# A change to a kernel

A Trainium2 kernel in raw Bass. Each change is traced through the code before it is run; then its result is given, and at the end why.

## The inputs

From the reference program:

~~~python
kernel_name = 'mk_decoder_preln_d2_seqx_r8_1dfb91'
~~~

The reference program's inputs, by name, type and shape:

~~~text
x: float32 [8, 128, 128]
ctx_1024: float32 [8, 128, 128]
mask_Bx1xSxS2_ik1: int32 [8, 1, 128, 128]
L0_attn_W_in: float32 [128, 128]
L0_attn_W_val: float32 [128, 128]
L0_attn_W_q: float32 [128, 128]
L0_attn_W_mix: float32 [4, 128]
L0_attn_W_rout: float32 [128, 128]
L0_attn_W_up: float32 [128, 128]
L0_attn_W_gate: float32 [128, 128]
L0_attn_W_down: float32 [128, 128]
L0_attn_logit_decay: float32 [4, 32]
L0_attn_initial_state: float32 [4, 32]
L0_xattn_Wq: float32 [128, 128]
L0_xattn_bq: float32 [128]
L0_xattn_Wk: float32 [128, 128]
L0_xattn_bk: float32 [128]
L0_xattn_Wv: float32 [128, 128]
L0_xattn_bv: float32 [128]
L0_xattn_Wo: float32 [128, 128]
L0_xattn_bo: float32 [128]
L0_ffn_router_w: float32 [16, 128]
L0_ffn_bias: float32 [16]
L0_ffn_gate_w: float32 [16, 128, 128]
L0_ffn_up_w: float32 [16, 128, 128]
L0_ffn_down_w: float32 [16, 128, 128]
L0_ffn_sh_gate_w: float32 [128, 256]
L0_ffn_sh_up_w: float32 [128, 256]
L0_ffn_sh_down_w: float32 [256, 128]
L1_attn_lt_w_in: float32 [384, 128]
L1_attn_lt_b_in: float32 [384]
L1_attn_lt_w_out: float32 [128, 128]
L1_attn_lt_b_out: float32 [128]
L1_attn_st_w_in: float32 [384, 128]
L1_attn_st_b_in: float32 [384]
L1_attn_st_w_out: float32 [128, 128]
L1_attn_st_b_out: float32 [128]
L1_attn_protos: float32 [8, 128]
L1_attn_fus_w: float32 [128, 256]
L1_attn_fus_b: float32 [128]
L1_ffn_centroids: float32 [8, 128]
L1_ffn_W1: float32 [8, 128, 512]
L1_ffn_b1: float32 [8, 512]
L1_ffn_W2: float32 [8, 512, 128]
L1_ffn_b2: float32 [8, 128]
~~~

## The kernel

This version passes the check below. Parts that the changes do not touch are left out, as marked.

~~~python
from contextlib import ExitStack
import concourse.bass as bass
from concourse import mybir
F32 = mybir.dt.float32
F16 = mybir.dt.float16
BF16 = mybir.dt.bfloat16
I32 = mybir.dt.int32
ALU = mybir.AluOpType
ACT = mybir.ActivationFunctionType
X = mybir.AxisListType.X
B, S, D = 8, 128, 128
H, HD = 16, 8
# ... lines 13 to 25 left out
SEGS = 8
# ... lines 27 to 30 left out
        self.kind, self.i, self.n, self.norm = kind, i, n, norm
def one(ap):
    return ap.rearrange("p a n -> p (a n)")
def program(nc, A, out):
    ctx = ExitStack()
    with ctx:
# ... lines 37 to 42 left out
        x_all = sb("x_all", [128, B, D])
        xn = sb("xn", [128, B, D])
        xnT_all = sb("xnT_all", [128, B * S])
        xnT = sb("xnT", [128, 2 * S])
# ... lines 47 to 54 left out
        ones_f = sb("ones_f", [128, 128], F16)
# ... lines 56 to 58 left out
        wa = sb("wa", [128, 7 * D + NS])
        decay_in = sb("decay_in", [128, 2])
        wb = sb("wb", [128, 6 * D])
        wd = sb("wd", [128, 10 * D + SEGS])
# ... lines 63 to 68 left out
        b2_sb = sb("b2_sb", [E1, D])
        wg = sb("wg", [128, B * S])
        cand = sb("cand", [128, B * S])
        local_gate = sb("local_gate", [128, B * S])
        states = sb("states", [128, B * S])
# ... lines 74 to 76 left out
        ctxT = sb("ctxT", [128, 2, 2, S])
        ctx_tok = sb("ctx_tok", [128, 2, 2, D])
        mask_in = sb("mask_in", [128, 2, 2, S], I32)
        qkv = sb("qkv", [128, 2, 3 * D])
        rope_c = sb("rope_c", [128, 2, 2 * D])
        rope_s = sb("rope_s", [128, 2, 2 * D])
# ... lines 83 to 87 left out
        qkT = sb("qkT", [128, 3, 8, S], F16)
        mix_rep = qkT[:, 0:2, :, :].rearrange("p s a b -> p (s a b)").bitcast(F32).rearrange("p (b d) -> p b d", b=B)
        qmT = sb("qmT", [128, 2, G, S], F16)
# ... lines 91 to 94 left out
        weighted_sb = sb("weighted_sb", [128, 2, 2, S])
        num_sum = sb("num_sum", [128, 2, 2, S])
        inv_sum = sb("inv_sum", [128, 2, S])
        aoT = sb("aoT", [128, 3, 2, S])
        longT = sb("longT", [128, 2, S])
        short = sb("short", [128, 2, D])
        shortT = sb("shortT", [128, 2, S])
        lone = sb("lone", [128, 2, 2, 2])
        lone_x = sb("lone_x", [128, 2, 2, D])
        seg_m = sb("seg_m", [128, 2, 4])
        seg_c = sb("seg_c", [128, 2, SEGS])
        onehot = sb("onehot", [128, 2, SEGS], F16)
# ... lines 107 to 109 left out
        masked = sb("masked", [128, 2, S])
        mask_any = sb("mask_any", [128, 2, 2])
        mask_b = sb("mask_b", [128, 2, 2, S], BF16)
# ... lines 113 to 132 left out
        gatesT = sb("gatesT", [E1, B * S])
        xT_hi = sb("xT_hi", [128, B * S], F16)
        xT_lo = sb("xT_lo", [128, B * S], F16)
# ... lines 136 to 142 left out
        w1 = sb("w1", [128, 2, 2 * 512 + FC1])
        w1_hi = sb("w1_hi", [128, 2, 2 * 512], F16)
        w1_lo = sb("w1_lo", [128, 2, 2 * 512], F16)
        hid, hid_hi, hid_lo = (a[:, :, :, :].rearrange("p s h (c t) -> p s (h c) t", c=2) for a in (probs, p_hi, p_lo))
        sc = [pb("sc0", 1024), pb("sc1", 1024)]
        bk4, bk5, bk6, bk7 = (pb(f"bk{n}", 512) for n in (4, 5, 6, 7))
        bk7h = bk7[:, :].bitcast(F16)
        bank_a, bank_b = sc[0][:, 0:512], sc[0][:, 512:1024]
        bank_c, bank_d = sc[1][:, 0:512], sc[1][:, 512:1024]
# ... lines 152 to 157 stand in the diff
        ld_ctx_t, ld_ctx, ld_mask = ([sem(f"{n}_{k}") for k in "ab"] for n in ("ld_ctx_t", "ld_ctx", "ld_mask"))
        wait_held, wait_held_p = sem("wait_held"), sem("wait_held_p")
        ld_w0 = [sem("ld_w0a"), sem("ld_w0b"), sem("ld_w0c")]
        ld_w1 = [sem("ld_w1a"), sem("ld_w1b")]
        stored = sem("stored")
        ready, made = sem("ready"), sem("made")
        ln_stats, ln_step, xn_done, xnT_ps, xnT_sb, x_done, x_end = (
            sem(n) for n in ("ln_stats", "ln_step", "xn_done", "xnT_ps", "xnT_sb", "x_done", "x_end"))
# ... lines 166 to 169 left out
        qk_ps, v_ps, rope_m, rope_rd, qkv_sb, v_sb = (
            sem(n) for n in ("qk_ps", "v_ps", "rope_m", "rope_rd", "qkv_sb", "v_sb"))
# ... lines 172 to 177 left out
        (d_seg_ps, d_onehot, d_bits_m, d_bits, d_cnt_ps, d_long, d_short_ps, d_lx, d_short, d_shT_ps,
         d_shT, e_mask, e_q, e_any) = (
            sem(n) for n in ("d_seg_ps", "d_onehot", "d_bits_m", "d_bits", "d_cnt_ps", "d_long",
                             "d_short_ps", "d_lx", "d_short", "d_shT_ps", "d_shT", "e_mask", "e_q", "e_any"))
# ... lines 182 to 186 left out
        f_whi, f_wlo, f_h, f_gelu, f_hi_d, f_hi_a, f_lo, f_y, f_acc = (
# ... lines 188 to 196 left out
        KIND = {"cross": 0, "long": 0, "segment": 1, "given": 2}
        OUT_B = 4
        OUT_D = 6
        def cross(i):
            return Pair("cross", i, 2 * i, i)
        def long(j):
            return Pair("long", j, UNITS_D + 4 * j, j)
        def segment(j):
            return Pair("segment", j, UNITS_D + 2 + 4 * j, None)
        def given(j):
            return Pair("given", j, UNITS_D + 2 * B + 2 * j, B // 2 + j)
        def slot_of(p):
            return 2 if p.kind == "given" and p.i % 2 == 0 else 0
# ... lines 210 to 215 left out
        def rows_of(p):
            return bk6[:, 256:512] if p.kind == "long" and p.i == 0 else bk5[:, 0:256]
        def stacks_of(p):
            return (q_seg, k_seg, SPLIT_ROWS + BITS) if p.kind == "segment" else (q_stack, k_stack, SPLIT_ROWS)
        def parts(p, s):
            if p.kind == "given":
                return xn[:, slot_of(p) + s, :], ctx_tok[:, p.i % 2, s, :], ctx_tok[:, p.i % 2, s, :]
            return qkv[:, s, 0:D], qkv[:, s, D:2 * D], qkv[:, s, 2 * D:]
# ... lines 224 to 229 left out
        def attention_de(stage):
            n = B // 2
            order = [pair(j) for j in range(n) for pair in (long, segment)] + [given(j) for j in range(n)]
            count = len(order)
            at = lambda t: order[t] if 0 <= t < count else None
            for t in range(count + 2):
                r, p, q, done = at(t), at(t - 1), at(t - 2), at(t - 3)
                nxt = at(t + 1)
                stage(r, p, q, nxt=nxt if nxt and nxt.kind != "segment" else None,
                      late=done if done and done.kind == "segment" else None,
# ... lines 240 to 246 left out
        def _(sp):
            for h in range(2):
                half = slice(HALF * h, HALF * (h + 1))
# ... lines 250 to 256 left out
            sp.dma_start(wd[:, :], A["wd"]).then_inc(ld_wb, 16)
# ... lines 258 to 277 left out
            with sp.Fori(1, E0ALL // DEPTH) as p:
                for slot in range(DEPTH):
                    sp.wait_ge(c_whi, DEPTH * (p - 1) + slot + 1)
                    sp.wait_ge(c_wlo, DEPTH * (p - 1) + slot + 1)
                    sp.dma_start(w0[:, slot, :], A["w0"][bass.ds(DEPTH * p + slot, 1)].rearrange("a d n -> (a d) n"))\
                      .then_inc(ld_w0[slot], 16)
# ... lines 284 to 288 left out
            for e in range(2):
                sp.dma_start(w1[:, e, :], A["w1"][e]).then_inc(ld_w1[e], 16)
            for n in range(UNITS_D, given(0).n):
                move_weighted(n)
            for i in range(2, B // 2):
                sp.wait_ge(u_vpad, given(i - 2).n + 2)
                sp.wait_ge(e_any, 3 * (i - 2) + 1)
                load_pair(i)
                for n in range(given(i - 2).n, given(i - 1).n):
                    move_weighted(n)
            for n in range(given(B // 2 - 2).n, given(B // 2 - 1).n + 2):
                move_weighted(n)
            with sp.Fori(1, E1 // 2) as p:
                for slot in range(2):
                    sp.wait_ge(f_wlo, 2 * p - 1 + slot)
                    sp.wait_ge(f_gelu, 16 * p + 8 * slot - 8)
                    sp.dma_start(w1[:, slot, :], A["w1"][bass.ds(2 * p + slot, 1)].rearrange("a d n -> (a d) n"))\
                      .then_inc(ld_w1[slot], 16)
# ... lines 307 to 310 left out
        def _(pool):
# ... lines 312 to 320 left out
            pool.memset(ones_f[:, :], 1.0).then_inc(ready, 1)
# ... lines 322 to 337 left out
            pool.wait_ge(ready, 3)
            for s in range(2):
                pool.memset(own(s, 1), 1.0)
            pool.memset(k_stack[:, :, :].rearrange("p s (h c) -> p s h c", c=SLOT)[:, :, :, 24:26], MAX_SCALE)\
                .then_inc(ready, 1)
            def weights_low(e, slot):
# ... lines 344 to 353 stand in the diff
                _, _, v = parts(p, s)
                if p.kind == "cross":
                    pool.wait_ge(v_sb, n + 1)
                elif p.kind == "given":
                    pool.wait_ge(ld_ctx[p.i % 2], 16 * (p.i // 2) + 16)
                else:
# ... lines 360 to 364 left out
            def split_high(p, s):
# ... lines 366 to 373 left out
                elif p.kind == "given":
# ... lines 375 to 378 left out
                if n >= 2:
                    back = 2 if p.kind == "cross" or p.kind == "given" and p.i or n < UNITS_D + 2 else 4
# ... lines 381 to 391 left out
            def split_low(r, s):
# ... lines 393 to 397 left out
                pool.tensor_tensor(qs[:, :, 16:24], heads(qq), qs[:, :, 0:8], ALU.subtract)
                pool.tensor_tensor(ks[:, :, 8:16], heads(kk), ks[:, :, 0:8], ALU.subtract).then_inc(u_lo, 1)
            def stage(r, p, q, nxt=None, late=None, ahead=None, last=None):
                if p:
                    copy_values(p, 0)
                if r:
                    if r.kind == "segment":
# ... lines 405 to 408 left out
                    copy_values(p, 1)
                if ahead:
                    rsqrt(ahead, 4, at=4)
                if nxt and nxt.kind != "given":
                    rsqrt((LN_B if nxt.kind == "cross" else LN_D) + nxt.norm, 2)
# ... lines 414 to 419 stand in the diff
                    pool.wait_ge(e_any, 3 * nxt.i + 3)
                    pool.tensor_tensor(rstd_any[:, at:at + 2], rstd[:, at:at + 2], mask_any[:, :, 1], ALU.mult)\
# ... lines 422 to 429 stand in the diff
                pool.wait_ge(c_ghi, n + 1)
                pool.tensor_tensor(gated_lo[:, k % DEPTH, :], gated[:, k % DEPTH, :], gated_hi[:, k % DEPTH, :],
                                   ALU.subtract).then_inc(c_glo, 1)
            rsqrt(LN_C + 1, 4)
            pool.wait_ge(xn_done, XN_C + B)
# ... lines 435 to 450 left out
            weights1_low(2, 0)
            with pool.Fori(1, E1 // 2 - 1) as p:
                for k in range(2):
                    weights1_low(2 * p + k + 1, (k + 1) % 2)
            weights1_low(E1 - 1, 1)
        @block.scalar
        def _(act):
# ... lines 458 to 460 left out
            def evac_parts(ffn, h):
                t, bank = slice(h * 512, (h + 1) * 512), (bk5, bk6)[h][:, :]
# ... lines 463 to 465 left out
            evac_xT(xnT_all[:, 0:512], bk4[:, :], 1)
            evac_xT(xnT_all[:, 512:1024], bk5[:, :], 2)
# ... lines 468 to 474 left out
            for k, (dst, banks) in enumerate(((cand, (bank_c, bank_d)), (local_gate, (bk4[:, :], bk5[:, :])))):
# ... lines 476 to 482 left out
            def weights_high(e, count, slot):
                act.wait_ge(ld_w0[slot], 16 * count)
# ... lines 485 to 487 left out
                act.activation(w0_hi[:, slot, :], w0[:, slot, :], ACT.Copy).then_inc(c_whi, 1)
            def weights1_high(e, count, slot):
                act.wait_ge(ld_w1[slot], 16 * count)
                if not (isinstance(e, int) and e < 2):
                    act.wait_ge(f_y, 2 * e - 2)
                act.activation(w1_hi[:, slot, :], w1[:, slot, 0:1024], ACT.Copy).then_inc(f_whi, 1)
# ... lines 494 to 496 left out
            def values_in(r, s):
# ... lines 498 to 500 left out
                act.activation(qkv[:, s, 2 * D:], bk6[:, 384:512], ACT.Copy).then_inc(v_sb, 1)
            def inputs(r, s):
                act.wait_ge(u_vpad, r.n - 1 + s)
                act.wait_ge(qk_ps, r.n + s + 1)
                act.activation(qkv[:, s, :], bk5[:, 0:384], ACT.Copy).then_inc(qkv_sb, 1)
# ... lines 506 to 518 left out
            def stage(r, p, q, nxt=None, late=None, ahead=None, last=None):
# ... lines 520 to 522 left out
                if late:
                    act.wait_ge(d_short_ps, late.i + 1)
                    act.activation(longT[:, :, :].rearrange("p s t -> p (s t)"), bk4[:, 0:256], ACT.Identity,
                                   bias=lt_bo[:, 0:1]).then_inc(d_long, 1)
                if r and r.kind in ("cross", "long"):
                    evac_xT(xnT[:, :], rows_of(r), (XT_B if r.kind == "cross" else XT_D) + r.i + 1)
# ... lines 529 to 534 left out
                if r and r.kind in ("long", "segment"):
# ... lines 536 to 542 left out
                if late:
                    act.wait_ge(d_shT_ps, late.i + 1)
                    act.activation(shortT[:, :, :].rearrange("p s t -> p (s t)"), bk4[:, 0:256], ACT.Copy)\
                       .then_inc(d_shT, 1)
# ... lines 547 to 550 left out
                if r:
# ... lines 552 to 554 left out
                        stacks(r.n, 0)
                    if r.kind == "cross" and not p:
                        values_in(r, 1)
                    if r.kind in ("long", "segment"):
                        inputs(r, 1)
                if p:
# ... lines 561 to 568 stand in the diff
                    router_exp(last, 0)
            def router_exp(ffn, h):
                some = sg[:, HALF * h:HALF * (h + 1), 0:{LN_C: E0, LN_F: E1}[ffn]]
                act.wait_ge(r_low, ROUTED[ffn] + h + 1)
                act.activation(some, some, ACT.Exp, scale=-1.0).then_inc(r_exp, 1)
            attention_b(stage)
# ... lines 575 to 606 left out
            def gelu(n, k):
                for fc in range(FC1):
                    act.wait_ge(f_h, 4 * n + fc + 1)
                    act.activation(hid[:, k % 2, fc, :], (bank_a, bank_b, bank_c, bank_d)[fc], ACT.Gelu,
                                   bias=w1[:, k // 2, 1024 + fc:1025 + fc]).then_inc(f_gelu, 1)
# ... lines 612 to 615 left out
            for k in range(4):
                if k == 3:
                    weights1_high(2, 2, 0)
# ... lines 619 to 628 left out
            with act.Fori(1, E1 // 2 - 1) as p:
                for k in range(4):
                    if k % 2 == 1:
                        weights1_high(2 * p + k // 2 + 1, p + 1 + k // 2, (k // 2 + 1) % 2)
                    gelu(4 * p + k, k)
                    hidden_high(4 * p + k, k)
            for k in range(4):
                if k == 1:
                    weights1_high(E1 - 1, E1 // 2, 1)
# ... lines 638 to 640 left out
        def _(pe):
# ... lines 642 to 648 left out
            def run_ahead(count):
                for _ in range(count):
                    pe.matmul(bk7[:, :].rearrange("p (g q) -> p g q", g=G), ones_f[:, :],
                              ones_f[:, :].unsqueeze(1).to_broadcast([128, G, S]), start=True, stop=True)
# ... lines 653 to 655 left out
            transposes(bk4[:, :], 0, 4)
            run_ahead(3)
            transposes(bk5[:, :], 4, 4, at=4)
            run_ahead(2)
            pe.wait_ge(ld_wa, 32)
            W = {name: wa[:, k * D:(k + 1) * D] for k, name in
                 enumerate(("in", "val", "gate", "q", "up", "rout", "down"))}
            pe.wait_ge(xnT_sb, 2)
            for b in range(B):
                mm = pe.matmul(bk6[:, NS * b:NS * b + NS], xnT_all[:, b * S:(b + 1) * S], wa[:, 7 * D:],
# ... lines 666 to 670 left out
            for k, (bank, name) in enumerate(((bank_a, "in"), (bank_b, "in"), (bank_c, "val"), (bank_d, "val"),
                                              (bk4[:, :], "gate"), (bk5[:, :], "gate"))):
# ... lines 673 to 683 left out
            def stack_T(p, s):
# ... lines 685 to 688 left out
                if s == 0 and p.kind == "segment":
# ... lines 690 to 697 left out
            def mask_pass(dst, mask, swap):
                wide = dst.rearrange("p (g q) -> p g q", g=G)
                if swap:
                    pe.matmul(wide, mask, ident_b[:, :].unsqueeze(1).to_broadcast([128, G, S]), start=True, stop=True)
                else:
                    pe.matmul(wide, ident_b[:, :], mask.unsqueeze(1).to_broadcast([128, G, S]), start=True, stop=True)
            def heads(p, s, half, rows, stationary, moving, swap):
                mask = p.kind == "given"
# ... lines 706 to 708 left out
                for g in range(G):
                    for jj in range(2):
                        r = slice(32 * (2 * half + jj), 32 * (2 * half + jj) + rows)
# ... lines 712 to 715 left out
            def scores(p, s, half):
                n = p.n + s
                rows = SPLIT_ROWS + BITS if p.kind == "segment" else SPLIT_ROWS
                pe.wait_ge(u_qkT, n + 1)
                if n == 0 and half == 0:
                    pe.wait_ge(x_done, 2)
                if p.kind == "given":
# ... lines 723 to 736 left out
            def stack_maxima(p, s, following):
                n, q_all = p.n + s, stacks_of(p)[0]
                if following:
                    pe.wait_ge(u_qkT, n + 2)
                    for _ in range(4):
                        pe.matmul(bk7[:, 256:512].rearrange("p (g q) -> p g q", g=2), ident_h[:, :],
                                  ident_h[:, :].unsqueeze(1).to_broadcast([128, 2, S]), start=True, stop=True)
# ... lines 744 to 748 left out
            def weigh(n, s, half, r):
# ... lines 750 to 756 left out
                for jj in range(2):
                    for g in range(G):
                        c = slice((jj * G + g) * 128, (jj * G + g + 1) * 128)
# ... lines 760 to 764 left out
            def read_out(h):
# ... lines 766 to 768 left out
                for b in range(HALF):
                    t = slice(h * 512 + b * 128, h * 512 + b * 128 + 128)
                    dst = (bk4, sc[0])[h][:, b * 128:(b + 1) * 128]
# ... lines 772 to 774 left out
            def keep_busy(bank, count):
                for _ in range(count):
                    pe.matmul(bank.rearrange("p (g q) -> p g q", g=G), ident_h[:, :],
                              ident_h[:, :].unsqueeze(1).to_broadcast([128, G, S]), start=True, stop=True)
            def normed(r):
                if r.kind == "cross":
                    if r.i:
                        pe.wait_ge(rope_rd, r.n)
                    transposes(bk5[:, 0:256], XN_B + r.n, 2)
# ... lines 784 to 787 left out
            def inputs(r, s, q):
                if r.kind == "cross":
# ... lines 790 to 794 left out
                    add_bias(bk5[:, :], B_QK, 512)
                    out_q = bk5[:, :].rearrange("p (a b c) -> p a b c", a=2, b=2)
                    for k, lhs in enumerate((xnT[:, s * S:(s + 1) * S], context)):
                        mm = pe.matmul(out_q[:, :, k, :], lhs,
                                       wb[:, 2 * k * D:2 * (k + 1) * D].rearrange("p (a c) -> p a c", a=2),
# ... lines 800 to 806 left out
                    pe.matmul(bk6[:, 384:512], context, wb[:, 4 * D:5 * D], start=False, stop=True,
                              skip_group_check=True).then_inc(v_ps, 1)
                elif r.kind in ("long", "segment"):
                    at, bias = (0, B_LT) if r.kind == "long" else (3, B_ST)
                    pe.wait_ge(xnT_sb, XT_D + r.i + 1)
                    if s == 1 or r.kind == "segment":
                        pe.wait_ge(qkv_sb, r.n + s - UNITS_D)
                    elif r.i == 0:
                        pe.wait_ge(c_acc, 2 * E0ALL)
                    add_bias(bk5[:, 0:384], bias, 384)
                    pe.matmul(bk5[:, 0:384], xnT[:, s * S:(s + 1) * S], wd[:, at * D:(at + 3) * D],
                              start=False, stop=True, skip_group_check=True).then_inc(qk_ps, 1)
# ... lines 819 to 837 stand in the diff
                dst = bk4[:, 256 + 128 * s:384 + 128 * s]
                pe.wait_ge(u_norm, q.n + 1 + s)
                if q.kind == "given":
                    if s == 0:
                        pe.wait_ge(x_done, OUT_D + B // 2)
                        if q.i:
# ... lines 844 to 847 left out
                if q.kind == "cross":
                    if s == 0:
                        pe.wait_ge(x_done, 2 + q.i)
                    add_bias(dst, B_O, 128)
                    mm = pe.matmul(dst, aoT[:, 0, s, :], wb[:, 5 * D:], start=False, stop=True, skip_group_check=True)
                    if s == 1:
                        mm.then_inc(o_ps, 1)
            def late_projection(late, r, s):
# ... lines 856 to 863 stand in the diff
                add_bias(dst, B_STO, 128)
                mm = pe.matmul(dst, aoT[:, 1, s, :], wd[:, 7 * D:8 * D], start=False, stop=True, skip_group_check=True)
                if s == 1:
                    mm.then_inc(d_short_ps, 1)
            def late_transposes(late):
                pe.wait_ge(d_short, late.i + 1)
                pe.wait_ge(d_long, late.i + 1)
# ... lines 871 to 880 stand in the diff
                    pe.matmul(dst, longT[:, s, :], wd[:, 8 * D:9 * D], start=False, stop=False,
                              skip_group_check=True)
                    mm = pe.matmul(dst, shortT[:, s, :], wd[:, 9 * D:10 * D], start=False, stop=True,
                                   skip_group_check=True)
                mm.then_inc(o_ps, 1)
            def logits(ffn, h):
                bank, weights, width = (bk4, bk5)[h], *{LN_C: (r_w[:, 0:E0], E0), LN_F: (r_w[:, E0:], E1)}[ffn]
                pe.wait_ge(xnT_sb, XT_OF[ffn] + h + 1)
                if h == 0:
                    if ffn == LN_C:
                        pe.wait_ge(x_done, 1 + B // 2)
                    else:
                        pe.wait_ge(x_end, B // 2 - 1)
                for k in range(HALF):
                    b = HALF * h + k
                    mm = pe.matmul(bank[:, width * k:width * (k + 1)], xnT_all[:, b * S:(b + 1) * S], weights,
                                   start=True, stop=True)
                mm.then_inc(r_ps, 1)
            def gate_up(e, n, k):
                slot, h = k // 2 % DEPTH, k % 2
                if isinstance(n, int):
                    e, h = place(n)
                    slot = e % DEPTH
                if h == 0:
                    pe.wait_ge(c_wlo, e + 1)
                t = slice(h * 512, (h + 1) * 512)
                for bank, c in ((GATE[k % DEPTH], slice(0, 128)), (UP[k % DEPTH], slice(128, 256))):
                    pe.matmul(bank, w0_hi[:, slot, c], xT_hi[:, t], start=True, stop=False)
                    pe.matmul(bank, w0_lo[:, slot, c], xT_hi[:, t], start=False, stop=False)
                    mm = pe.matmul(bank, w0_hi[:, slot, c], xT_lo[:, t], start=False, stop=True)
                mm.then_inc(c_gu, 1)
            def hidden(e, n, k, chunks=range(FC1)):
                slot, h = k // 2, k % 2
                if h == 0:
                    pe.wait_ge(f_wlo, e + 1)
                t = slice(h * 512, (h + 1) * 512)
                for fc in chunks:
                    if not (isinstance(n, int) and n == 0):
                        pe.wait_ge(f_gelu, 4 * n - 3 + fc)
                    bank, c = (bank_a, bank_b, bank_c, bank_d)[fc], slice(fc * 128, (fc + 1) * 128)
                    pe.matmul(bank, w1_hi[:, slot, c], xT_hi[:, t], start=True, stop=False)
                    pe.matmul(bank, w1_lo[:, slot, c], xT_hi[:, t], start=False, stop=False)
                    pe.matmul(bank, w1_hi[:, slot, c], xT_lo[:, t], start=False, stop=True).then_inc(f_h, 1)
            def stage(r, p, q, nxt=None, late=None, ahead=None, last=None):
# ... lines 925 to 930 left out
                if r and r.kind == "long" and not p:
                    keep_busy(bank_d, 7)
                if r and r.kind in ("cross", "long"):
# ... lines 934 to 940 left out
                if last:
                    logits(last, 0)
                    pe.wait_ge(x_hi, X_HI[last] + 1)
                    keep_busy(bk5[:, :], 4)
                if r:
                    inputs(r, 0, q)
                    if r.kind == "segment":
                        segments(r)
                if q:
                    weigh(q.n + 1, 1, 1, r)
                if p:
                    stack_maxima(p, 0, True)
# ... lines 953 to 958 stand in the diff
                    keep_busy(bk5[:, :], 4)
                if r and r.kind == "cross" and not p:
                    read_out(1)
                    keep_busy(bank_d, 2)
                if r and r.kind == "long" and not p:
# ... lines 964 to 971 stand in the diff
                    output(q, 0)
                if p:
                    scores(p, 1, 1)
# ... lines 975 to 980 stand in the diff
                        gate_up(0, 0, 0)
                    else:
                        hidden(0, 0, 0, range(2))
                    pe.wait_ge(r_low, ROUTED[last] + 1)
                if p:
                    weigh(p.n, 0, 1, r)
                    stack_maxima(p, 1, r)
                if r:
# ... lines 989 to 996 stand in the diff
                    if last:
                        output(q, 0)
                    output(q, 1)
                elif q and q.kind == "given":
                    output(q, 0)
                    output(q, 1)
                if ahead:
                    transposes(bk5[:, :], XN_OF[ahead], 4, at=4)
# ... lines 1005 to 1009 left out
            keep_busy(bk5[:, :], 18)
            attention_b(stage)
            def down(n, k):
                slot = place(n)[0] % DEPTH if isinstance(n, int) else k // 2 % DEPTH
# ... lines 1014 to 1016 left out
                bank = (bk4, bk5)[place(n)[1] if shared else k % 2]
# ... lines 1018 to 1021 left out
                for b in range(HALF):
                    t = slice(b * 128, (b + 1) * 128)
                    first = place(n)[0] == 0 and b == 0 if shared else True
                    dst, g_hi, g_lo = bank[:, t], gated_hi[:, k % DEPTH, t], gated_lo[:, k % DEPTH, t]
                    pe.matmul(dst, g_hi, w0_hi[:, slot, 256:384], start=first, stop=False, skip_group_check=shared)
                    pe.matmul(dst, g_hi, w0_lo[:, slot, 256:384], start=False, stop=False, skip_group_check=shared)
                    mm = pe.matmul(dst, g_lo, w0_hi[:, slot, 256:384], start=False, stop=True, skip_group_check=shared)
                mm.then_inc(c_y, 1)
            gate_up(1, 1, 1)
            keep_busy(bk5[:, :], 13)
            transposes(bk6[:, :], XN_C + 4, 4)
            down(0, 0)
            logits(LN_C, 1)
# ... lines 1035 to 1051 left out
            def mixed(n, k, first):
                slot, h = k // 2, k % 2
# ... lines 1054 to 1057 left out
                for b in range(HALF):
                    t = slice(b * 128, (b + 1) * 128)
                    dst = (bk4, bk5)[h][:, t]
                    for fc in range(FC1):
                        c = slice(512 + fc * 128, 512 + (fc + 1) * 128)
                        pe.matmul(dst, hid_hi[:, h, fc, t], w1_hi[:, slot, c], start=b == 0 and fc == 0, stop=False,
                                  skip_group_check=True)
                        pe.matmul(dst, hid_hi[:, h, fc, t], w1_lo[:, slot, c], start=False, stop=False,
                                  skip_group_check=True)
                for fp in range(2):
                    pe.wait_ge(f_lo, 2 * n + fp + 1)
                    for b in range(HALF):
                        t = slice(b * 128, (b + 1) * 128)
                        for fc in (2 * fp, 2 * fp + 1):
                            c = slice(512 + fc * 128, 512 + (fc + 1) * 128)
                            mm = pe.matmul((bk4, bk5)[h][:, t], hid_lo[:, h, fc, t], w1_hi[:, slot, c], start=False,
# ... lines 1074 to 1076 left out
            keep_busy(bk5[:, :], 12)
            transposes(bk6[:, :], XN_F + 4, 4)
            keep_busy(bk5[:, :], 2)
            logits(LN_F, 1)
# ... lines 1081 to 1109 left out
        def _(dve):
# ... lines 1111 to 1124 left out
            def norm_apply(first, count, group, at=0, scale=rstd):
                dve.wait_ge(ln_step, LN_STEPS * group + LN_STEPS)
                for k in range(count):
                    dve.tensor_scalar(xn[:, at + k, :], seq(first + k), mv[:, at + k, 0:1],
                                      scale[:, at + k:at + k + 1], ALU.subtract, ALU.mult).then_inc(xn_done, 1)
# ... lines 1130 to 1143 left out
            dve.tensor_tensor(mix_e[:, :, :], mix, mix_m[:, :].unsqueeze(2).to_broadcast([128, B, NS]), ALU.subtract)\
# ... lines 1145 to 1150 left out
            for b in range(B):
                op = dve.tensor_copy(mix_rep[:, b, :].rearrange("p (n c) -> p n c", n=NS),
                                     mix_e[:, b, :].unsqueeze(2).to_broadcast([128, NS, D // NS]))
# ... lines 1154 to 1159 left out
            dve.scalar_tensor_tensor(bias[0:2, :], bias_hi[:, :], ident[0:2, 1:2], bias_in[:, :], ALU.mult, ALU.subtract)\
               .then_inc(made, 1)
            def update(h):
                t = slice(h * 512, (h + 1) * 512)
                dve.wait_ge(a_silu, h + 1)
                dve.tensor_tensor(cand[:, t], cand[:, t], wg[:, t], ALU.mult).then_inc(a_upd, 1)
            def scan(h):
                dve.wait_ge(a_upd, h + 1)
                for b in range(HALF * h, HALF * (h + 1)):
                    tb = slice(b * S, (b + 1) * S)
                    op = dve.tensor_tensor_scan(states[:, tb], decay[:, 0:1].to_broadcast([128, S]), cand[:, tb],
                                                decay_in[:, 1:2], ALU.mult, ALU.add)
                step(op)
            def read(h):
                t = slice(h * 512, (h + 1) * 512)
# ... lines 1175 to 1184 left out
            def add_read(h):
                xs = x_all[:, HALF * h:HALF * (h + 1), :].rearrange("p b d -> p (b d)")
                dve.wait_ge(a_out, h + 1)
                dve.tensor_tensor(xs, (bk4, sc[0])[h][:, 0:512], xs, ALU.add).then_inc(x_done, 1)
# ... lines 1189 to 1193 left out
            dve.wait_ge(x_done, 1)
# ... lines 1195 to 1197 left out
            def maxima(p, s, half):
                n, (q_all, _, top) = p.n + s, stacks_of(p)
                dve.wait_ge(u_s, 2 * n + half + 1)
                dve.tensor_reduce(smax[:, s, 8 * half:8 * half + 8],
                                  sc[half][:, :].rearrange("p (h k) -> p h k", k=S), X, ALU.max).then_inc(u_max, 1)
# ... lines 1203 to 1209 left out
                dve.scalar_tensor_tensor(slots[:, :, :, top + 1], m, -1.0 / MAX_SCALE, slots[:, :, :, top],
                                         ALU.mult, ALU.subtract).then_inc(u_m, 1)
            def normalise(q, s):
# ... lines 1213 to 1215 left out
                if s == 0 and q.i:
                    free = {"cross": (o_ps, q.i), "long": (d_short_ps, q.i), "segment": (d_short_ps, q.i),
                            "given": (given_ps, q.i)}[q.kind]
# ... lines 1219 to 1222 left out
            def rotate(p, s):
                n = p.n + s
                dve.wait_ge(qk_ps, n + 1)
                if n >= 2:
                    dve.wait_ge(u_lo, n - 1)
                dve.tensor_tensor(rope_c[:, s, :], bk5[:, 0:256], rope[:, 0:256], ALU.mult)
                dve.tensor_tensor(rope_s[:, s, :], bk5[:, 256:512], rope[:, 256:512], ALU.mult).then_inc(rope_rd, 1)
                dve.wait_ge(rope_rd, n + 1)
# ... lines 1231 to 1237 stand in the diff
                dve.tensor_reduce(seg_m[:, :, 0], logits, X, ALU.max).then_inc(d_lx, 1)
                dve.wait_ge(d_lx, 9 * i + 1)
                dve.tensor_tensor(seg_c[:, :, :], logits, each(seg_m[:, :, 0]), ALU.is_equal).then_inc(d_lx, 1)
                dve.wait_ge(d_lx, 9 * i + 2)
                dve.tensor_tensor(seg_c[:, :, :], seg_c[:, :, :], falling, ALU.mult).then_inc(d_lx, 1)
                dve.wait_ge(d_lx, 9 * i + 3)
                dve.tensor_reduce(seg_m[:, :, 1], seg_c[:, :, :], X, ALU.max).then_inc(d_lx, 1)
                dve.wait_ge(d_lx, 9 * i + 4)
                dve.tensor_tensor(onehot[:, :, :], seg_c[:, :, :], each(seg_m[:, :, 1]), ALU.is_equal)\
# ... lines 1247 to 1249 left out
                for s in range(2):
                    op = dve.tensor_tensor(seg_code[:, s, :, :], code,
                                           onehot[:, s:s + 1, :].to_broadcast([128, 2 * BITS, SEGS]), ALU.mult)
                op.then_inc(d_lx, 1)
                dve.wait_ge(d_lx, 9 * i + 5)
                dve.tensor_reduce(seg_bits[:, :, :].rearrange("p s c -> p (s c)"),
# ... lines 1256 to 1262 stand in the diff
                dve.tensor_reduce(seg_m[:, :, 2], seg_cnt[:, :, :], X, ALU.add).then_inc(d_lx, 1)
            def alone(p):
                i = p.i
                dve.wait_ge(d_lx, 9 * i + 7)
                dve.tensor_scalar(lone[:, i % 2, :, 0], seg_m[:, :, 2], 1.0, None, ALU.is_equal)
                dve.tensor_scalar(lone[:, i % 2, :, 1], seg_m[:, :, 2], 1.0, None, ALU.not_equal).then_inc(d_lx, 1)
                dve.wait_ge(d_lx, 9 * i + 8)
                for s in range(2):
                    op = dve.tensor_scalar(lone_x[:, i % 2, s, :], xn[:, s, :], lone[:, i % 2, s, 0:1], None, ALU.mult)
                op.then_inc(d_lx, 1)
# ... lines 1273 to 1290 left out
            def outputs(q):
                at = bk4[:, 256:512].rearrange("p (s d) -> p s d", s=2)
                if q.kind == "cross":
                    dve.wait_ge(o_ps, q.i + 1)
                    dve.tensor_tensor(both(q.i), at, both(q.i), ALU.add).then_inc(x_done, 1)
                elif q.kind == "given":
# ... lines 1297 to 1301 left out
                elif q.kind == "segment":
                    dve.wait_ge(o_ps, OUT_B + q.i + 1)
                    dve.tensor_tensor(both(q.i), at, both(q.i), ALU.add).then_inc(x_done, 1)
            def short_rows(q):
                dve.wait_ge(d_long, q.i + 1)
                for s in range(2):
                    op = dve.scalar_tensor_tensor(short[:, s, :], bk4[:, 256 + 128 * s:384 + 128 * s],
                                                  lone[:, q.i % 2, s, 1:2], lone_x[:, q.i % 2, s, :], ALU.mult,
                                                  ALU.add)
                op.then_inc(d_short, 1)
            def low_part(ffn, h):
                t = slice(h * 512, (h + 1) * 512)
                dve.wait_ge(x_hi, X_HI[ffn] + h + 1)
                dve.tensor_tensor(xT_lo[:, t], xnT_all[:, t], xT_hi[:, t], ALU.subtract).then_inc(x_lo, 1)
# ... lines 1316 to 1322 left out
            def of_half(h):
                return slice(HALF * h, HALF * (h + 1))
# ... lines 1325 to 1335 left out
            def clamp(ffn, h):
                width = {LN_C: E0, LN_F: E1}[ffn]
                dve.wait_ge(r_ps, ROUTED[ffn] + h + 1)
                dve.tensor_scalar(sg[:, of_half(h), 0:width],
                                  (bk4, bk5)[h][:, 0:HALF * width].rearrange("p (b e) -> p b e", b=HALF), -88.0, None,
# ... lines 1341 to 1393 left out
                link(dve.tensor_tensor(s, r, picked[:, of_half(h), 0:E1], ALU.mult))
                link(dve.tensor_reduce(total, s, X, ALU.add))
                link(dve.reciprocal(total, total))
                wide = total.unsqueeze(2).to_broadcast([128, HALF, E1])
                dve.tensor_tensor(gates1[:, of_half(h), :], s, wide, ALU.mult).then_inc(r_gates, 1)
                link(dve.tensor_tensor(comb1[:, :, of_half(h)].rearrange("p e b -> p b e"), s, wide, ALU.mult))
# ... lines 1400 to 1405 stand in the diff
                if p:
                    maxima(p, 0, 1)
                if r and r.kind == "cross":
                    rotate(r, 0)
                if r and r.kind == "cross" and not p:
                    add_read(1)
                    dve.wait_ge(x_done, 2)
                if r and r.kind == "segment":
# ... lines 1414 to 1421 stand in the diff
                    if ahead == LN_C:
                        dve.wait_ge(x_done, 4)
                    else:
                        dve.wait_ge(x_end, 2)
                    norm_stats(0, 4, ahead, at=4)
                if last:
# ... lines 1428 to 1437 left out
                if r and r.kind == "given":
# ... lines 1439 to 1441 left out
                if r and r.kind == "long":
                    inputs_segment(segment(r.i))
# ... lines 1444 to 1451 left out
                if late:
                    outputs(late)
                if nxt and nxt.kind == "given":
                    masks_given(nxt)
                    dve.wait_ge(x_done, OUT_D + nxt.i + 1)
                    norm_stats(2 * nxt.i, 2, LN_D + nxt.norm, at=slot_of(nxt))
                if r and r.kind == "segment":
                    alone(r)
                if nxt and nxt.kind != "given":
                    if r and r.kind == "segment":
                        dve.wait_ge(d_lx, 9 * r.i + 9)
                    norm_apply(2 * nxt.i, 2, (LN_B if nxt.kind == "cross" else LN_D) + nxt.norm)
                if q and q.kind in ("cross", "given"):
                    outputs(q)
                if last:
                    if last == LN_C:
                        dve.wait_ge(x_done, 5)
# ... lines 1469 to 1475 left out
            dve.wait_ge(x_done, 2 + B // 2)
            def add_experts(y, done, weights, e, n, k, h, before):
# ... lines 1478 to 1480 left out
                for b in range(HALF):
                    bb = HALF * h + b
                    w = weights[:, e, bb:bb + 1] if isinstance(e, int) else one(weights[:, bass.ds(e, 1), bb:bb + 1])
                    op = dve.scalar_tensor_tensor(x_all[:, bb, :], (bk4, bk5)[k % 2][:, b * 128:(b + 1) * 128], w,
                                                  x_all[:, bb, :], ALU.mult, ALU.add)
                op.then_inc(done, 1)
            def add_shared(h):
                xs = x_all[:, of_half(h), :].rearrange("p b d -> p (b d)")
                dve.wait_ge(c_y, 2 * h + 2)
                dve.tensor_tensor(xs, (bk4, bk5)[h][:, :], xs, ALU.add).then_inc(c_acc, 2)
# ... lines 1491 to 1545 left out
            def hidden_low(n, k, fp):
                fc = slice(2 * fp, 2 * fp + 2)
                dve.wait_ge((f_hi_d, f_hi_a)[fp], 2 * n + 2)
                dve.tensor_tensor(hid_lo[:, k % 2, fc, :], hid[:, k % 2, fc, :], hid_hi[:, k % 2, fc, :],
                                  ALU.subtract).then_inc(f_lo, 1)
# ... lines 1551 to 1579 left out
def kernel(**inputs):
# ... lines 1581 to 1587 left out
    feature = np.arange(D)
    partner = feature // HD * HD + (feature + HD // 2) % HD
    inv = 1.0 / 10000.0 ** (np.arange(0, HD, 2, dtype=np.float32) / np.float32(HD))
    angle = np.arange(S, dtype=np.float32)[:, None] * np.tile(inv.astype(np.float32), 2 * H)[None, :]
# ... lines 1592 to 1595 left out
    rows = lambda w: w.reshape(G, 2, 2 * HD, D).transpose(1, 0, 2, 3).reshape(D, D)
    pairs = lambda t: np.ascontiguousarray(t.reshape(B // 2, 2, 128, 128).transpose(0, 2, 1, 3))
    gate = np.concatenate([a[R0 + "sh_gate_w"].reshape(D, 2, 128).transpose(1, 0, 2), a[R0 + "gate_w"]])
    up = np.concatenate([a[R0 + "sh_up_w"].reshape(D, 2, 128).transpose(1, 0, 2), a[R0 + "up_w"]])
    down = np.concatenate([a[R0 + "sh_down_w"].reshape(2, 128, D), a[R0 + "down_w"]])
    fus = T(L1 + "fus_w")
    arrays = {
# ... lines 1603 to 1615 left out
        "wd": np.concatenate([T(L1 + "lt_w_in"), T(L1 + "st_w_in"), rows(T(L1 + "lt_w_out")), rows(T(L1 + "st_w_out")),
                              fus[:D], fus[D:], T(L1 + "protos")], axis=1),
# ... lines 1618 to 1625 left out
        "w1": np.concatenate([a[R1 + "W1"], a[R1 + "W2"].reshape(E1, FC1, 128, D).transpose(0, 2, 1, 3)
                              .reshape(E1, 128, FC1 * D), a[R1 + "b1"].reshape(E1, FC1, 128).transpose(0, 2, 1)], axis=2),
# ... lines 1628 to 1634 left out
    out = nc.dram_tensor("out", (B, S, D), F32, kind="ExternalOutput").ap()
    program(nc, args, out)
    return run(nc, [feed], core_ids=[0]).results[0]["out"]
~~~

## The check

Each version is built for the chip and then run in the instruction-level simulator with its race detector on. The run must end, and the outputs must be finite and agree with the reference within bounds. A version can fail by a data race, a semaphore race, a deadlock, NaN or inf, wrong values, a read of memory that it has not written, or a refusal by the build. The simulator fills memory that was never written with NaN and refuses most reads of bytes that still belong to an earlier tile.

## Change 1, to the kernel above

~~~diff
--- before.py
+++ after.py
@@ -152,6 +152,7 @@
         GATE = (bank_a, bank_b, bk6[:, :])
         UP = (bank_c, bank_d, bk7[:, :])
         WEIGHTED = bk6[:, 0:256]
+        SEGMENT = bk5[:, 384:416]
         own = lambda s, at: v_pad[:, s, :, :].rearrange("p g (i c) -> p (g i) c", c=48)[:, :, at:2 * HD:2]
         ld_wa, ld_wb, ld_const, ld_ident = (sem(n) for n in ("ld_wa", "ld_wb", "ld_const", "ld_ident"))
         ld_x = [sem("ld_x_a"), sem("ld_x_b")]
@@ -344,10 +345,12 @@
                 pool.wait_ge(c_whi, e + 1)
                 pool.tensor_tensor(w0_lo[:, slot, :], w0[:, slot, :], w0_hi[:, slot, :], ALU.subtract)\
                     .then_inc(c_wlo, 1)
-            def weights1_low(e, slot):
+            def weights1_low(e, slot, columns=slice(0, 1024)):
                 pool.wait_ge(f_whi, e + 1)
-                pool.tensor_tensor(w1_lo[:, slot, :], w1[:, slot, 0:1024], w1_hi[:, slot, :], ALU.subtract)\
-                    .then_inc(f_wlo, 1)
+                op = pool.tensor_tensor(w1_lo[:, slot, columns], w1[:, slot, columns], w1_hi[:, slot, columns],
+                                        ALU.subtract)
+                if columns.stop == 1024:
+                    op.then_inc(f_wlo, 1)
             heads = lambda a: a.rearrange("p (h c) -> p h c", c=HD)
             def copy_values(p, s):
                 n = p.n + s
@@ -414,6 +417,8 @@
                 if r:
                     split_high(r, 1)
                     split_low(r, 1)
+                if r and r.kind == "given":
+                    weights1_low(r.i // 2, r.i // 2, slice(512 * (r.i % 2), 512 * (r.i % 2) + 512))
                 if nxt and nxt.kind == "given":
                     at = slot_of(nxt)
                     rsqrt(LN_D + nxt.norm, 2, at=at)
@@ -422,8 +427,6 @@
                         .then_inc(e_q, 1)
                 if r and r.kind == "cross" and r.i:
                     weights_low(r.i - 1, r.i - 1)
-                if r and r.kind == "given" and r.i >= 2:
-                    weights1_low(r.i - 2, r.i - 2)
             rsqrt(LN_B, 2)
             attention_b(stage)
             def gated_low(n, k):
@@ -561,8 +564,8 @@
                     stacks_m(p.n + 1, 1)
                 if r and r.kind == "cross" and r.i:
                     weights_high(r.i - 1, 1, r.i - 1)
-                if r and r.kind == "given" and r.i >= 2:
-                    weights1_high(r.i - 2, 1, r.i - 2)
+                if r and (r.kind, r.i) in (("segment", B // 2 - 1), ("given", 1)):
+                    weights1_high(r.i % 3, 1, r.i % 3)
                 if ahead:
                     evac_parts(ahead, 0)
                 if last:
@@ -819,19 +822,14 @@
                     if s == (1 if r.i else 0) and r.kind == "long":
                         if r.i >= 1:
                             pe.wait_ge(d_lx, 9 * r.i - 3)
-                        if r.i >= 2:
-                            pe.wait_ge(d_short, r.i - 1)
-                            pe.wait_ge(d_shT, r.i - 1)
                         for k in range(2):
-                            mm = pe.matmul(bk4[:, 384 + 8 * k:392 + 8 * k], xnT[:, k * S:(k + 1) * S], wd[:, 10 * D:],
+                            mm = pe.matmul(SEGMENT[:, 8 * k:8 * k + 8], xnT[:, k * S:(k + 1) * S], wd[:, 10 * D:],
                                            start=True, stop=True)
                         mm.then_inc(d_seg_ps, 1)
             def segments(r):
                 pe.wait_ge(d_onehot, r.i + 1)
-                if r.i >= 2:
-                    pe.wait_ge(x_done, OUT_D + r.i - 1)
                 for s in range(2):
-                    mm = pe.matmul(bk4[:, 400 + 8 * s:408 + 8 * s], ones_f[:, :], onehot[:, s, :],
+                    mm = pe.matmul(SEGMENT[:, 16 + 8 * s:24 + 8 * s], ones_f[:, :], onehot[:, s, :],
                                    start=True, stop=True)
                 mm.then_inc(d_cnt_ps, 1)
             def output(q, s):
@@ -856,8 +854,6 @@
                 pe.wait_ge(u_norm, late.n + 1 + s)
                 if s == 0:
                     pe.wait_ge(x_done, OUT_D + late.i)
-                    if r.kind == "segment":
-                        pe.wait_ge(d_lx, 9 * r.i + 6)
                     pe.matmul(bk4[:, 0:256], wd[:, 6 * D:7 * D], aoT[:, 0, :, :].rearrange("p s t -> p (s t)"),
                               start=True, stop=True)
                 dst = bk4[:, 256 + 128 * s:384 + 128 * s]
@@ -871,10 +867,8 @@
                 for s in range(2):
                     mm = pe.transpose(bk4[:, 128 * s:128 * s + 128], short[:, s, :], ident[:, :])
                 mm.then_inc(d_shT_ps, 1)
-            def late_fusion(late, r):
+            def late_fusion(late):
                 pe.wait_ge(d_shT, late.i + 1)
-                if r.kind == "long":
-                    pe.wait_ge(d_lx, 9 * r.i + 2)
                 for s in range(2):
                     dst = bk4[:, 256 + 128 * s:384 + 128 * s]
                     add_bias(dst, B_FUS, 128)
@@ -953,6 +947,8 @@
                     scores(p, 1, 0)
                 if q:
                     weigh(q.n + 1, 1, 0, r)
+                if late:
+                    late_transposes(late)
                 if p:
                     scores_T(p, 0, 1, True)
                 if ahead:
@@ -964,8 +960,6 @@
                     keep_busy(bank_d, 10)
                 if r:
                     stack_T(r, 0)
-                if late:
-                    late_transposes(late)
                 if q and q.kind == "segment":
                     late_projection(q, r, 0)
                 elif q and q.kind == "cross" and not last:
@@ -975,6 +969,8 @@
                     scores_T(p, 0, 0, True)
                 if r:
                     inputs(r, 1, q)
+                if late:
+                    late_fusion(late)
                 if last:
                     pe.wait_ge(x_lo, X_HI[last] + 1)
                     if last == LN_C:
@@ -989,8 +985,6 @@
                     scores(r, 0, 0)
                 if p:
                     weigh(p.n, 0, 0, r)
-                if late:
-                    late_fusion(late, r)
                 if q and q.kind == "segment":
                     late_projection(q, r, 1)
                 elif q and q.kind == "cross":
@@ -1231,7 +1225,7 @@
                 dve.tensor_tensor(qkv[:, s, 0:2 * D], rope_c[:, s, :], rope_s[:, s, :], ALU.add).then_inc(rope_m, 1)
             def inputs_segment(p):
                 i = p.i
-                logits = bk4[:, 384:400].rearrange("p (s e) -> p s e", s=2)
+                logits = SEGMENT[:, 0:16].rearrange("p (s e) -> p s e", s=2)
                 each = lambda a: a.unsqueeze(2).to_broadcast([128, 2, SEGS])
                 falling = small[:, 0:SEGS].unsqueeze(1).to_broadcast([128, 2, SEGS])
                 dve.wait_ge(d_seg_ps, i + 1)
@@ -1256,7 +1250,7 @@
                                   seg_code[:, :, :, :].rearrange("p s c e -> p (s c) e"), X, ALU.add).then_inc(d_bits_m, 1)
             def counts(p):
                 i = p.i
-                in_each = bk4[:, 400:416].rearrange("p (s e) -> p s e", s=2)
+                in_each = SEGMENT[:, 16:32].rearrange("p (s e) -> p s e", s=2)
                 dve.wait_ge(d_cnt_ps, i + 1)
                 dve.tensor_tensor(seg_cnt[:, :, :], in_each, onehot[:, :, :], ALU.mult).then_inc(d_lx, 1)
                 dve.wait_ge(d_lx, 9 * i + 6)
@@ -1400,6 +1394,8 @@
             def stage(r, p, q, nxt=None, late=None, ahead=None, last=None):
                 if p:
                     maxima(p, 0, 0)
+                if late:
+                    short_rows(late)
                 if r and r.kind == "given":
                     dve.wait_ge(e_q, r.i + 1)
                     norm_apply(2 * r.i, 2, LN_D + r.norm, at=slot_of(r), scale=rstd_any)
@@ -1414,8 +1410,6 @@
                     counts(r)
                 if q:
                     normalise(q, 0)
-                if late:
-                    short_rows(late)
                 if nxt and nxt.kind != "given":
                     norm_stats(2 * nxt.i, 2, (LN_B if nxt.kind == "cross" else LN_D) + nxt.norm)
                 if ahead:
~~~

### Trace

1. Hunks in order.
- `SEGMENT = bk5[:, 384:416]` is a new view of bank bk5.
- `weights1_low` gains `columns`; `f_wlo` rises only for the upper half.
- Pool calls it at every given pair, in halves; the old call at `r.i >= 2` goes.
- ACT `weights1_high` moves to (segment, 3) and (given, 1).
- PE prototype logits and counts move from bk4 384:416 to bk5 384:416; waits on `d_short`, `d_shT` and `x_done` go.
- `late_projection` and `late_fusion` lose their `d_lx` waits.
- `late_transposes` and `late_fusion` move earlier on PE.
- DVE reads of logits and counts move to bk5; `short_rows` moves earlier.

2. Weight halves. Given 0: e=0, slot 0, columns 0:512. Given 1: e=0, columns 512:1024, with `stop == 1024`, so `f_wlo` becomes 1. Given 2: e=1, columns 0:512. Given 3: e=1, columns 512:1024, `f_wlo` becomes 2. ACT: segment 3 gives 3 % 3 = 0, so e=0, slot 0, count 1; given 1 gives e=1. Then `f_whi` is 1 at the stage before given 0 and 2 one stage before given 2. Pool waits for `f_whi` >= 1, 1, 2, 2, all met by earlier ACT work. The unincremented first half precedes the incremented half on Pool, whose queue is strict FIFO and whose cores each work on their own partitions. PE reads behind `f_wlo >= e + 1`. Could one core still be writing the first half when the second completes? Each core takes its share in order, so its first half comes first. Totals match `2 * p - 1 + slot` in the SP loop: trip p=1 needs 1 and 2.

3. Are the new w1 reads loaded? SP issues `sp.dma_start(w1[:, e, :], A["w1"][e])` before its weighted moves of D, and ACT waits for `ld_w1[slot] >= 16`. No printed alias covers `w1_hi` or `w1_lo`. `e < 2` skips the `f_y` wait, as these are first writes.

4. Late chain, for deadlock. Take t=4: r=long 2, p=segment 1, q=long 1, late=segment 0. ACT first waits for `d_short_ps >= 1`, raised by PE's `late_projection` in stage 3, and raises `d_long`. DVE `short_rows` waits for that and raises `d_short`. PE `late_transposes` waits for both and raises `d_shT_ps`; ACT copies and raises `d_shT`; PE `late_fusion` follows `inputs(r, 1, q)`. ACT's printed work ahead of the copy needs row transposes and possibly `inputs(r, 0)`, both earlier on PE. DVE has only `maxima(p, 0, 0)` ahead. No cycle appears in the printed lines; ACT 536-542 are left out.

5. Data overlap in bk4. `late_projection` s=1 writes bk4 384:512, formerly shared with segment values. With those values gone, the dropped `d_lx` waits have no bytes to protect there. bk4 remains ordered by `x_done`, `d_short`, `d_long` and `d_shT`.

6. Data overlap in bk5. `add_bias(bk5[:, 0:384], bias, 384)` and its projection use columns 0:384, and SEGMENT starts at 384, so the bytes are disjoint. A `start=True` on either side clears bits of the bank, not data. Does a SEGMENT matmul fall inside an open group of the projection? No: it is issued after the accumulating `stop=True` matmul, and each SEGMENT matmul is a single pass with its own start. The next bias again starts afresh, judging by its following `start=False`. Values are safe from accumulation trouble.

7. Bank sharing in bk5, first trip: t=0, r=long 0. `inputs(r, 0)` ends with `.then_inc(qk_ps, 1)`. That releases ACT's `act.wait_ge(qk_ps, ...)` for an evacuation of s=0 from bk5; the s=1 form is printed as `act.activation(qkv[:, s, :], bk5[:, 0:384], ACT.Copy).then_inc(qkv_sb, 1)`. For r.i=0 the condition `s == (1 if r.i else 0)` holds at s=0, so PE goes straight on to `pe.matmul(SEGMENT[:, 8 * k:8 * k + 8], ...)`. No wait on `qkv_sb` stands between. PE therefore writes bk5 on all four quadrants while ACT may read the same bank. The Trainium skill's PSUM page says that two engines on one bank and quadrant collide even at disjoint columns, and that the hardware does not arbitrate. Formerly the logits went to bk4, away from this evacuation.

8. Same place, DVE side. After `d_seg_ps` reaches 1, DVE runs `dve.tensor_reduce(seg_m[:, :, 0], logits, X, ALU.max)` on bk5, again beside ACT's read. PE's `inputs(r, 1)` waits for `qkv_sb` >= 1 and `xnT_sb`, neither raised by DVE; its bias write to bk5 carries no `d_lx` wait. The two DVE reads raise `d_lx` to 1 and 2, and no printed PE wait before that bias asks for those values.

9. A middle trip: r=long 1. `inputs(r, 1)` raises `qk_ps`, then `pe.wait_ge(d_lx, 6)`, an old count from segment 0, then SEGMENT is written while ACT evacuates s=1. Segment 1: `inputs(r, 0)` raises `qk_ps`; `segments` waits only for `d_onehot >= 2`, which says nothing of ACT's read, then writes `SEGMENT[:, 16 + 8 * s:24 + 8 * s]`. DVE `counts` reads bk5 beside ACT's read. Last trip, pair 3, is alike.

10. Is the bank a unit that this kernel respects elsewhere? `short_rows` waits for `d_long`, though it reads neither `longT` nor bk4 0:256; ACT's read of bk4 0:256 is what that wait keeps apart. The removed `pe.wait_ge(d_shT, r.i - 1)` likewise kept ACT's read of 0:256 from a write at 384:400. Both order disjoint columns of one bank, so the kernel was written against bank conflicts. The move into bk5 brings no counterpart.

11. Operand legality: PE writes fp32 to PSUM, DVE reads one PSUM input per instruction (`onehot` is in SBUF), and the output stays within one bank. All legal.

12. Weighing. Weight halves and the late chain close. The remaining fault is unordered access to bank bk5: PE's SEGMENT write against ACT's evacuation, met at the first long pair and repeated each pair, with DVE's reads against ACT and the next bias after it. The bytes never overlap, so a byte-only detector would let it pass; the check counts bank conflicts as races. The forecast is a data race of the bank-conflict kind.

Verdict before the run: it fails with a data race (chance of passing: 23 in 100).

### Result

The version failed with a data race.

~~~text
PsumBankConflict: PSUM bank conflict (core 0): Activation READ(bk5) and the earlier PE WRITE(bk5) both use PSUM bank 5, partitions 0-31, and nothing orders them: the earlier instruction is PE instruction #1374 and engine Activation is only synchronized with PE instructions through #1372.
Prior Instruction I-3161 :  PE Matmult out=[dt.float32@bk5_set+392:[[512, 128], [1, 8]]] in=[dt.float32@wd_set+1280:[[1288, 128], [1, 8]], dt.float32@xnT_set+128:[[256, 128], [1, 128]]] start_tensor_calc=True stop_tensor_calc=True tile_size=(128, 128) tile_position=(0, 0)  update:S[d_seg_ps]++1
Current Instruction I-1221 : ACT Activation wait:S[qk_ps]>=9 out=[dt.float32@qkv_set:[[768, 128], [1, 384]]] in=[dt.float32@bk5_set:[[512, 128], [1, 384]], 0, 1, 0] func=ActivationFunctionType.Copy  update:S[qkv_sb]++1
~~~

## Trying a fix

Steps 7 to 9 found it: PE #1374 writes the second logits at `bk5` 392, while `qk_ps` 9 already releases ACT's read. Logits must follow `qkv_sb`; counts must fall between evacuation and bias, and `d_lx` must cover DVE's reads before that bias.

~~~diff
--- before.py
+++ after.py
@@ -815,4 +815,6 @@
                     if s == 1 or r.kind == "segment":
                         pe.wait_ge(qkv_sb, r.n + s - UNITS_D)
+                        if s == 0:
+                            pe.wait_ge(d_lx, 9 * r.i + 6)
                     elif r.i == 0:
                         pe.wait_ge(c_acc, 2 * E0ALL)
@@ -820,5 +822,6 @@
                     pe.matmul(bk5[:, 0:384], xnT[:, s * S:(s + 1) * S], wd[:, at * D:(at + 3) * D],
                               start=False, stop=True, skip_group_check=True).then_inc(qk_ps, 1)
-                    if s == (1 if r.i else 0) and r.kind == "long":
+                    if s == 1 and r.kind == "long":
+                        pe.wait_ge(qkv_sb, r.n + 2 - UNITS_D)
                         if r.i >= 1:
                             pe.wait_ge(d_lx, 9 * r.i - 3)
@@ -828,4 +831,5 @@
                         mm.then_inc(d_seg_ps, 1)
             def segments(r):
+                pe.wait_ge(qkv_sb, r.n - UNITS_D)
                 pe.wait_ge(d_onehot, r.i + 1)
                 for s in range(2):
@@ -938,7 +942,7 @@
                     keep_busy(bk5[:, :], 4)
                 if r:
-                    inputs(r, 0, q)
                     if r.kind == "segment":
                         segments(r)
+                    inputs(r, 0, q)
                 if q:
                     weigh(q.n + 1, 1, 1, r)
~~~

Logits now follow ACT's second evacuation; `d_onehot` puts counts after DVE's logits reads, and `d_lx` 9i+6 puts the segment bias after the counts read. The next transposes follow through `xn_done`. The new risk is a deadlock: PE waits for ACT's `inputs(r, 1)` before late fusion, and ACT lines 547-550 are left out. The printed order of counts after `maxima(p, 0, 1)` speaks against a cycle. A second fault in the moved late chain could also show. Chance of passing: 77 in 100.

The patched version passed the check.

The bank conflict is gone and the feared deadlock did not appear; the patched version was not run on a chip. The waits cure the fault and keep `SEGMENT` in bk5. They give up overlap of PE's logits with ACT's evacuation, pair 0 issues its logits at `s == 1`, and PE's segment bias now waits for DVE's read of the counts. The try's argument against a deadlock also rests on left-out lines: the printed code does not show where PE issues the scores that `maxima(p, 0, 1)` waits for. The pass shows that no cycle arose there.

## Why change 1 failed

The deciding rule is that two engines may not use one PSUM bank and quadrant at once, even at disjoint columns. The Trainium skill's PSUM page states it, and the message reports it for ACT's read of columns 0:384 and PE's write of columns 392:400. Before the change the logits and counts lay in bk4, away from ACT's evacuations of bk5.

A chip can be harmed: the page reports no arbitration, error 1004 and wrong data in colliding reads. Overlap here is possible, because the write directly follows the matmul that releases the read, but it was not run.

The trace in hindsight. Step 7 decided it: the same pair, trip and missing `qkv_sb` wait as in the message. Recounted, step 2's `f_whi` and `f_wlo` values and step 9's 6 (9 * 1 - 3) hold.

Step 10 is too narrow about `d_long`. That wait does keep ACT's read of bk4 0:256 apart from DVE's read of other columns. But `d_long` is raised after ACT's wait on `d_short_ps`, so it also orders PE's write of bk4 256:512 before `short_rows` reads those same columns, and it would be needed without any bank rule. The `d_shT` half holds.

Step 6 guessed at the left-out `add_bias`, and step 4 at left-out ACT lines. The further bk5 pairs of steps 8 and 9 were not reported; the patched version orders them too. It keeps the weight halves of step 2 and the moved late chain of step 4, so its pass supports both, in the simulator only.

To carry over. When small results move into spare columns of another PSUM bank, list every engine that reads or writes any column of that bank in the same quadrants, and find the wait that orders each against the new write and the new reads. Check especially a write issued right after the semaphore increment that releases another engine's evacuation.
